# A change to a kernel

A Trainium2 kernel in raw Bass. Each change is traced through the code before it is run; then its result is given, and at the end why.

## The inputs

From the reference program:

~~~python
kernel_name = 'mk_xattn_ffn_d2_seqx_r4_63d3e3'
~~~

The reference program's inputs, by name, type and shape:

~~~text
x: float32 [4, 512, 256]
ctx_1024: float32 [4, 512, 256]
mask_Bx1xSxS2_ik0: int32 [4, 1, 512, 512]
L0_xattn_W_Q: float32 [256, 256]
L0_xattn_W_K: float32 [256, 256]
L0_xattn_W_V: float32 [256, 256]
L0_xattn_W_O: float32 [256, 256]
L0_ffn_ln1_g: float32 [256]
L0_ffn_ln1_b: float32 [256]
L0_ffn_ln2_g: float32 [256]
L0_ffn_ln2_b: float32 [256]
L0_ffn_wq: float32 [256, 256]
L0_ffn_bq: float32 [256]
L0_ffn_wk: float32 [256, 256]
L0_ffn_bk: float32 [256]
L0_ffn_wv: float32 [256, 256]
L0_ffn_bv: float32 [256]
L0_ffn_wo: float32 [256, 256]
L0_ffn_bo: float32 [256]
L0_ffn_gate_w: float32 [256, 8]
L0_ffn_gate_b: float32 [8]
L0_ffn_w1: float32 [8, 256, 1024]
L0_ffn_b1: float32 [8, 1024]
L0_ffn_w2: float32 [8, 1024, 256]
L0_ffn_b2: float32 [8, 256]
L1_xattn_Wq: float32 [256, 256]
L1_xattn_bq: float32 [256]
L1_xattn_Wk: float32 [256, 256]
L1_xattn_bk: float32 [256]
L1_xattn_Wv: float32 [256, 256]
L1_xattn_bv: float32 [256]
L1_xattn_Wo: float32 [256, 256]
L1_xattn_bo: float32 [256]
L1_ffn_Wg: float32 [256, 256]
L1_ffn_bg: float32 [256]
L1_ffn_We: float32 [8, 256, 256]
L1_ffn_be: float32 [8, 256]
~~~

## The kernel

This version passes the check below. Parts that the changes do not touch are left out, as marked.

~~~python
from contextlib import ExitStack
import numpy as np
import concourse.bass as bass
from concourse import mybir
F32 = mybir.dt.float32
BF16 = mybir.dt.bfloat16
I32 = mybir.dt.int32
U32 = mybir.dt.uint32
ALU = mybir.AluOpType
ACT = mybir.ActivationFunctionType
AX = mybir.AxisListType
P = 128
B, S, D, H = 4, 512, 256, 16
# ... lines 14 to 34 left out
    def __init__(self, sem, per, lead=0):
        self.sem, self.per, self.lead = sem, per, lead
    def at(self, i, k=0):
        return i * self.per + (self.lead + k)
# ... lines 39 to 41 left out
class Memory:
    def __init__(self, nc, ctx):
        def sb(name, shape, dt=F32):
            return ctx.enter_context(nc.sbuf_tensor(name, shape, dt))
# ... lines 46 to 105 left out
        self.ps = ctx.enter_context(nc.psum_tensor("ps", [P, 8, 512], F32))
# ... lines 107 to 109 left out
        at = [0]
# ... lines 111 to 123 left out
        at[0] = 0
# ... lines 125 to 134 left out
        at[0] = 0
        self.we = take(self.r1, C * E * D, [C, E, D])
        self.be = take(self.r1, E * D, [E, D])
        at[0] = 0
# ... lines 139 to 146 left out
        at[0] = 0
# ... lines 148 to 154 left out
        at[0] = gate_from
        self.at_row = take(self.r2, NT * P // 2, [NT, P], BF16)
        at[0] = logits_from
        self.at_slot = take(self.r2, NT * 3 * SLOTS // 2, [NT, 3, SLOTS], BF16)
        at[0] = 0
        self.exps = take(self.r2, T * D, [T, D])
        at[0] = gate_from
# ... lines 162 to 167 left out
class Attention:
    def __init__(self, nc, stage, mem, dram, name, w, cross, norms, affine, cols, rows, masked, self_block,
                 fresh, rest, x_first=None, q_loaded=None, acc_stored=None):
        self.fresh, self.rest, self.x_first, self.q_loaded = fresh, rest, x_first, q_loaded
        self.mem, self.dram, self.name = mem, dram, name
        self.w, self.cross, self.norms, self.affine = mem.w[w], cross, norms, affine
# ... lines 174 to 187 left out
        if cross:
# ... lines 189 to 236 left out
def bias_of(a, n):
    at = a.cols["qk"] + (C if not of_query(n) else 0) + n % C
    return a.mem.cols[:, at:at + 1]
def load_stacks(sp, a, b, g):
    for dst, src in ((a.mem.qst[g], a.dram["q"]), (a.mem.kst[g], a.dram["k"])):
# ... lines 242 to 246 left out
    mem = a.mem
# ... lines 248 to 264 left out
    mem = a.mem
# ... lines 266 to 272 left out
        dve.wait_ge(a.s_ps.sem, a.s_ps.at(G, v + 1))
        ins = dve.tensor_reduce(out, mem.ps[:, bank, :], AX.X, ALU.max)
    ins.then_inc(a.s_max.sem, 1)
def load_mask(sp, a, b):
    sp.dma_start(a.mem.mint[:, :, :], a.dram["mask"][b]).then_inc(a.mask_loaded.sem, 16)
def mask_for_maxima(dve, a, b, t):
    if t == 0:
        dve.wait_ge(a.mask_loaded.sem, a.mask_loaded.at(b, 16))
    dve.tensor_scalar(a.mem.mbS[:, t, :], a.mem.mint[:, t, :], 0.0, MASKED, ALU.is_equal,
                      ALU.mult).then_inc(a.mbS_ready.sem, 1)
    dve.wait_ge(a.mbS_ready.sem, a.mbS_ready.at(b, t + 1))
def project_vector(dve, a):
    mem = a.mem
    ps = mem.ps
    last = a.norms - 1
    def statistics_first(b):
        if b:
            dve.wait_ge(a.aggr[0].sem, a.aggr[0].at(b - 1, T))
        for t in range(T):
            dve.bn_stats(mem.stats[:, t, :], mem.x[:, b, t, :]).then_inc(a.stat[0].sem, 1)
        for t in range(T):
            dve.wait_ge(a.stat[0].sem, a.stat[0].at(b, t + 1))
            dve.bn_aggr(mem.mv_in[:, b, t, :], mem.stats[:, t, :]).then_inc(a.aggr[0].sem, 1)
    def normalise_first(b):
        wait_alone(dve, a.scale[0].sem, a.scale[0].at(b, 2), a.passed["dve"])
        if type(b) is not int or b:
            dve.wait_ge(a.hT_ps.sem, a.hT_ps.at(b))
        for t in range(T):
            dve.tensor_scalar(mem.hn[:, t, :], mem.x[:, b, t, :], mem.mv_in[:, b, t, 0:1], mem.rstd_in[:, b, t:t + 1],
                              ALU.subtract, ALU.mult).then_inc(a.first_norm.sem, 1)
    def statistics(b):
        for t in range(T):
            if a.norms == 2:
                dve.wait_ge(a.first_norm.sem, a.first_norm.at(b, t + 1))
            src = mem.x[:, b, t, :] if a.norms == 1 else mem.hn[:, t, :]
            dve.bn_stats(mem.stats[:, t, :], src).then_inc(a.stat[last].sem, 1)
        for t in range(T):
            wait_alone(dve, a.stat[last].sem, a.stat[last].at(b, t + 1), a.passed["dve"])
            dve.bn_aggr(mem.mv[:, t, :], mem.stats[:, t, :]).then_inc(a.aggr[last].sem, 1)
    def normalise(b):
        wait_alone(dve, a.scale[last].sem, a.scale[last].at(b, 2), a.passed["dve"])
        if a.norms == 1 and (type(b) is not int or b):
            dve.wait_ge(a.hT_ps.sem, a.hT_ps.at(b))
        for t in range(T):
            src = mem.x[:, b, t, :] if a.norms == 1 else mem.hn[:, t, :]
            dve.tensor_scalar(mem.hn[:, t, :], src, mem.mv[:, t, 0:1], mem.rstd[:, t:t + 1],
                              ALU.subtract, ALU.mult).then_inc(a.hn_ready.sem, 1)
    def values(b, k):
        dve.wait_ge(a.v_ps.sem, a.v_ps.at(b, k + 1))
        for t in range(2):
            out = mem.v[:, b, :, 2 * k + t, :]
            got = ps[:, 6 + k, t * D:(t + 1) * D].rearrange("p (g d) -> p g d", g=NG)
            if a.rows is None:
                ins = dve.tensor_copy(out, got)
            else:
                row = mem.rows[:, a.rows, :].rearrange("p (g d) -> p g d", g=NG)
                ins = dve.tensor_tensor(out, got, row, ALU.add)
        ins.then_inc(a.v_ready.sem, 1)
    def rest(b, n):
        dve.wait_ge(a.hi.sem, a.hi.at(b, n + 1))
        dve.wait_ge(a.lo.sem, a.lo.at(b, n - 1))
        dve.scalar_tensor_tensor(mem.res[n % 2], ps[:, 2 + n, :], bias_of(a, n), mem.parts[n][:, 0, :],
                                 ALU.add, ALU.subtract).then_inc(a.r1.sem, 1)
    def body(b, ahead):
        if not a.cross:
            if ahead is not None:
                normalise_first(ahead)
                statistics(ahead)
            values(b, 0)
            if ahead is not None:
                normalise(ahead)
            values(b, 1)
        else:
            values(b, 0)
            values(b, 1)
        if ahead is None:
            if a.masked:
                for t in range(T):
                    mask_for_maxima(dve, a, 0, t)
            early_maxima(dve, a, 0)
# ... lines 353 to 361 stand in the diff
    early = B - 1
    def start(before=None):
        if a.x_first is not None:
            dve.wait_ge(*a.x_first)
        if a.norms == 2:
            for b in range(early):
                if b == early - 1:
                    dve.wait_ge(before.x_done.sem, before.x_done.at(early))
                statistics_first(b)
            dve.wait_ge(a.aggr[0].sem, a.aggr[0].at(early))
            normalise_first(0)
        statistics(0)
    def begin():
        normalise(0)
    def rest_of_batches():
        for sem, value in a.rest:
            dve.wait_ge(sem, value)
        if a.norms == 2:
            dve.wait_ge(a.aggr[1].sem, a.aggr[1].at(1))
            for b in range(early, B):
                statistics_first(b)
            dve.wait_ge(a.aggr[0].sem, a.aggr[0].at(B))
        each_batch(dve, body)
    return start, begin, rest_of_batches
def project_gpsimd(pool, a):
    mem = a.mem
    last = a.norms - 1
    def scale_first(b):
        pool.wait_ge(a.aggr[0].sem, a.aggr[0].at(b, T))
        pool.tensor_scalar(mem.var_in[:, b, :], mem.mv_in[:, b, :, 1], EPS, None, ALU.add).then_inc(a.scale[0].sem, 1)
        pool.wait_ge(a.scale[0].sem, a.scale[0].at(b, 1))
        pool.tensor_tensor(mem.rstd_in[:, b, :], mem.var_in[:, b, :], mem.neghalf[:, :], ALU.pow)\
            .then_inc(a.scale[0].sem, 1)
    def scale(b):
        wait_alone(pool, a.aggr[last].sem, a.aggr[last].at(b, T), a.passed["pool"])
        pool.tensor_scalar(mem.var[:, :], mem.mv[:, :, 1], EPS, None, ALU.add).then_inc(a.scale[last].sem, 1)
        pool.wait_ge(a.scale[last].sem, a.scale[last].at(b, 1))
        pool.tensor_tensor(mem.rstd[:, :], mem.var[:, :], mem.neghalf[:, :], ALU.pow).then_inc(a.scale[last].sem, 1)
    def third(b, n):
        pool.wait_ge(a.midp.sem, a.midp.at(b, n + 1))
        pool.tensor_tensor(mem.parts[n][:, 2, :], mem.res[n % 2], mem.parts[n][:, 1, :],
# ... lines 403 to 409 stand in the diff
        for b in range(B - 1):
            scale_first(b)
    scale(0)
    if a.norms == 2:
        scale_first(B - 1)
    if a.fresh:
        ones_beside(pool, a)
    each_batch(pool, body)
def ones_beside(pool, a):
    mem = a.mem
    pool.wait_ge(a.scale[-1].sem, 2)
    for s in range(NG):
        pool.memset(mem.kst[s][ROWS:P, :, :], 1.0).then_inc(a.preset.sem, 1)
    pool.wait_ge(a.preset.sem, NG)
    for g in range(2):
        pool.memset(mem.vg[g][:, :, :, DK + 1:VW], 0.0).then_inc(a.preset.sem, 1)
        pool.memset(mem.vg[g][:, :, :, DK:DK + 1], 1.0).then_inc(a.preset.sem, 1)
def project_scalar(act, a):
    mem = a.mem
    ps = mem.ps
    def tokens(b):
        for c in range(C):
            act.wait_ge(a.hT_ps.sem, a.hT_ps.at(b, c + 1))
            if c == 0:
                act.wait_ge(a.qk_ps.sem, a.qk_ps.at(b))
            if a.affine is None:
                ins = act.activation(mem.hT[:, c, :], ps[:, c, :], ACT.Copy)
            else:
                g, s = a.affine + c, a.affine + C + c
                ins = act.activation(mem.hT[:, c, :], ps[:, c, :], ACT.Identity, bias=mem.cols[:, s:s + 1],
                                     scale=mem.cols[:, g:g + 1])
            ins.then_inc(a.hT_ready.sem, 1)
    def context(b):
        for c in range(C):
            act.wait_ge(a.cT_ps.sem, a.cT_ps.at(b, c + 1))
            if c == 0:
                act.wait_ge(a.qk_ps.sem, a.qk_ps.at(b - 1, C))
            act.activation(mem.cT[:, c, :], ps[:, 6 + c, :], ACT.Copy).then_inc(a.cT_ready.sem, 1)
    def first_part(b, n):
        act.wait_ge(a.qk_ps.sem, a.qk_ps.at(b, n + 1))
        act.wait_ge(a.stored[n].sem, a.stored[n].at(b))
        act.activation(mem.parts[n][:, 0, :], ps[:, 2 + n, :], ACT.Identity, bias=bias_of(a, n))\
           .then_inc(a.hi.sem, 1)
    def second_part(b, n):
        act.wait_ge(a.r1.sem, a.r1.at(b, n + 1))
        act.activation(mem.parts[n][:, 1, :], mem.res[n % 2], ACT.Copy).then_inc(a.midp.sem, 1)
    def body(b, ahead):
        if a.cross and ahead is None:
            tokens(b)
        for n in range(QK + 1):
            if n == QK - 1 and not a.cross and ahead is not None:
                tokens(ahead)
            if n < QK:
                first_part(b, n)
            if n >= 1:
                second_part(b, n - 1)
            if a.cross and ahead is not None:
                if n == 0:
                    tokens(b)
                if n == QK - 2:
                    context(ahead)
    def begin():
        act.sem_inc(a.hT_ready.sem, a.hT_ready.lead)
        if a.cross:
            act.sem_inc(a.cT_ready.sem, a.cT_ready.lead)
        if a.cross:
            context(0)
        else:
            tokens(0)
    return begin, lambda: each_batch(act, body)
def project_tensor(pe, a):
    mem = a.mem
    ps = mem.ps
    kv = mem.cT if a.cross else mem.hT
    def turn_tokens(b):
        pe.wait_ge(a.hT_ready.sem, a.hT_ready.at(b))
        pe.wait_ge(a.hn_ready.sem, a.hn_ready.at(b, T))
        for c in range(C):
            for t in range(T):
                ins = pe.transpose(ps[:, c, t * P:(t + 1) * P], mem.hn[:, t, c * P:(c + 1) * P], mem.ident[:, :])
# ... lines 490 to 498 left out
    def body(b, ahead):
        if a.cross:
            if ahead is None:
# ... lines 502 to 512 left out
        for n in range(QK):
            if ahead is None and n < UNITS // EACH:
# ... lines 515 to 525 left out
            if a.cross and ahead is not None:
                if n == 0:
                    turn_tokens(b)
                if n == QK - 2:
                    turn_context(ahead)
            if n == QK - 2 and not a.cross and ahead is not None:
                turn_tokens(ahead)
    def begin():
        if a.cross:
# ... lines 535 to 538 left out
        if a.cross:
# ... lines 540 to 543 left out
def project_sync(sp, a):
    mem = a.mem
    def context(b):
        if a.cross:
            sp.wait_ge(a.cT_ps.sem, a.cT_ps.at(b))
            sp.dma_start(mem.cin[:, :, :], a.dram["ctx"][b]).then_inc(a.c_loaded.sem, 16)
    def parts(b, n):
        half = slice((n % C) * P, (n % C + 1) * P)
        out = a.dram["q" if of_query(n) else "k"][b, half, :, :]
# ... lines 553 to 612 left out
def attend_sync(sp, a, meanwhile, then=None):
    mem = a.mem
# ... lines 615 to 618 left out
    def body(b, first, last):
        for g in range(NG):
            G = NG * b + g
            ahead = (b, g + 2) if g < 2 else (b + 1, g - 2)
            if not (last and g >= 2):
                if not (first and g < 2):
                    sp.wait_ge(a.st_ps.sem, a.st_ps.at(G - 1))
                load_stacks(sp, a, *ahead)
# ... lines 627 to 635 left out
    def store(b):
        for k in range(2):
            sp.wait_ge(a.acc_ready.sem, a.acc_ready.at(b, k + 1))
            sp.dma_start(a.dram["acc"][b, :, 2 * k:2 * k + 2, :], mem.total_x[:, 2 * k:2 * k + 2, :])\
# ... lines 640 to 656 left out
    mem = a.mem
# ... lines 658 to 670 left out
    mem = a.mem
# ... lines 672 to 688 left out
    mem = a.mem
# ... lines 690 to 743 left out
    mem = a.mem
# ... lines 745 to 888 left out
    mem = a.mem
# ... lines 890 to 973 left out
class Mixture:
    def __init__(self, nc, stage, mem, dram, name, affine, gate_width, row, hidden, b2, weights, loads,
                 x_done, space, acc_stored, gathered, earlier, scattered=None, fetched=None):
        self.mem, self.dram, self.name, self.affine = mem, dram, name, affine
# ... lines 978 to 1020 left out
        self.x_ready = sig("x_ready", 1)
        if hidden is None:
            self.out_stored = sig("out_stored", 16)
def gate_vector(dve, m):
    mem = m.mem
    ps = mem.ps
    def statistics(b):
        if b:
            dve.wait_ge(m.aggr.sem, m.aggr.at(b - 1, T))
        for t in range(T):
            dve.bn_stats(mem.stats[:, t, :], mem.x[:, b, t, :]).then_inc(m.stat.sem, 1)
        for t in range(T):
            dve.wait_ge(m.stat.sem, m.stat.at(b, t + 1))
            dve.bn_aggr(mem.mv_g[:, b, t, :], mem.stats[:, t, :]).then_inc(m.aggr.sem, 1)
# ... lines 1035 to 1062 left out
    def start(before):
        dve.sem_inc(m.logit.sem, m.logit.lead)
        for b in range(early):
            if b == early - 1:
                dve.wait_ge(before.x_done.sem, before.x_done.at(early))
            statistics(b)
# ... lines 1069 to 1073 left out
    def rest_of_batches():
        for b in range(early, B):
            statistics(b)
# ... lines 1077 to 1083 left out
    mem = m.mem
# ... lines 1085 to 1090 left out
    mem = m.mem
# ... lines 1092 to 1124 left out
    mem = m.mem
# ... lines 1126 to 1154 left out
    mem = m.mem
# ... lines 1156 to 1210 left out
    mem = m.mem
# ... lines 1212 to 1240 left out
def expert_gpsimd(pool, m, done=()):
    mem = m.mem
    def gather(s):
        if s >= DEPTH:
            pool.wait_ge(m.tx_ps.sem, m.tx_ps.at(s - DEPTH, 1))
        pool.indirect_dma_start(mem.xg[s % DEPTH], None, m.dram["rows"],
# ... lines 1247 to 1253 left out
        for sem in (*stage.used, *stage.passed.values()):
            pool.sem_clear(sem)
    if m.hidden is None:
# ... lines 1257 to 1259 left out
        for t in range(NT):
            pool.indirect_dma_start(mem.yg[:, t, :], None, m.dram["slots"],
# ... lines 1262 to 1265 left out
    for s in range(SLOTS):
# ... lines 1267 to 1269 left out
        pool.indirect_dma_start(m.dram["y"], bass.IndirectOffsetOnAxis(ap=mem.target[:, s:s + 1], axis=0),
# ... lines 1271 to 1273 left out
    mem = m.mem
# ... lines 1275 to 1312 left out
    mem = m.mem
# ... lines 1314 to 1340 left out
def expert_tensor(pe, m):
    mem = m.mem
# ... lines 1343 to 1389 left out
    def body(s, j, i):
        if j == 0:
            held.clear()
        ahead = 0
        if m.hidden is not None:
            ahead = 1
# ... lines 1396 to 1401 left out
        if j < DEPTH - 1 and follows(s, ahead + 1):
            expert(s + ahead + 1, j + ahead + 1)
# ... lines 1404 to 1416 left out
def combine_sync(sp, m, out, loaded, next_loads, meanwhile=None):
    mem = m.mem
    rows = m.dram["rows"].rearrange("(b t p) d -> b p t d", b=B, t=T)
# ... lines 1420 to 1427 left out
    if m.hidden is not None:
        for b in range(B):
            sp.dma_start(mem.x[:, b, :, :], m.dram["acc"][b]).then_inc(m.acc_loaded.sem, 16)
# ... lines 1431 to 1433 left out
    if m.hidden is not None:
        all_stored(sp, m)
        y = m.dram["y"].rearrange("(b t p) d -> b p t d", b=B, t=T)
        for b in range(B):
            sp.dma_start(mem.yg[:, b * T:(b + 1) * T, :], y[b]).then_inc(m.fetched[b].sem, 16)
    else:
        def store(s, j, i):
            sp.wait_ge(m.y_ready.sem, m.y_ready.at(s, 1))
            sp.dma_start(m.dram["slots"][bass.ds(s * P, P), :], mem.y[j]).then_inc(m.stored[j].sem, 16)
        each_slot(sp, store)
    if out is not None:
        for b in range(B):
            sp.wait_ge(m.x_ready.sem, b + 1)
            sp.dma_start(out[b].rearrange("(t p) d -> p t d", p=P), mem.x[:, b, :, :]).then_inc(m.out_stored.sem, 16)
        sp.wait_ge(m.out_stored.sem, 16 * B)
def combine_vector(dve, m, between=()):
    mem = m.mem
    if m.hidden is not None:
        dve.wait_ge(m.acc_loaded.sem, 16 * B)
    for b in range(B):
        dve.wait_ge(m.fetched[b].sem, m.fetched[b].at(1))
        if m.hidden is not None:
            ins = dve.tensor_tensor(mem.x[:, b, :, :], mem.x[:, b, :, :], mem.yg[:, b * T:(b + 1) * T, :], ALU.add)
        else:
            for t in range(T):
                ins = dve.scalar_tensor_tensor(mem.x[:, b, t, :], mem.yg[:, b * T + t, :], mem.prob[:, b, t:t + 1],
                                               mem.x[:, b, t, :], ALU.mult, ALU.add)
        ins.then_inc(m.x_ready.sem, 1)
        if b < len(between):
            if b == 0:
                dve.wait_ge(m.x_ready.sem, 1)
            between[b]()
WA, WB, WC = 0, 1, 0
def program(nc, x, ctx_in, mask, wa, wb, wc, cols, rows, b1c, b2, gate0, w1, w2, gate1, we, be, out):
    dram = {
        "ctx": ctx_in.rearrange("b (t p) d -> b p t d", p=P),
        "mask": mask.rearrange("b o (t p) k -> b p (o t) k", p=P),
        "q": nc.dram_tensor("q_parts", (B, D, TERMS, S), BF16, kind="Internal").ap(),
        "k": nc.dram_tensor("k_parts", (B, D, TERMS, S), BF16, kind="Internal").ap(),
        "acc": nc.dram_tensor("residual", (B, P, T, D), F32, kind="Internal").ap(),
        "rows": nc.dram_tensor("token_rows", (NT * P, D), F32, kind="Internal").ap(),
        "slots": nc.dram_tensor("slot_rows", (SLOTS * P, D), F32, kind="Internal").ap(),
        "y": nc.dram_tensor("expert_rows", (NT * P, D), F32, kind="Internal").ap(),
    }
    with ExitStack() as ctx:
        mem = Memory(nc, ctx)
        x_first, x_rest, weights_a, weights_qo, loaded, setup, acc_stored = (ctx.enter_context(nc.semaphore(n)) for n in (
            "x_first", "x_rest", "weights_a", "weights_qo", "loaded", "setup", "acc_stored"))
        weights = [ctx.enter_context(nc.semaphore(f"weights{i}")) for i in range(2)]
        gathered, scattered, fetched = ([ctx.enter_context(nc.semaphore(f"{what}{j}")) for j in range(n)] for what, n in (
            ("gathered", DEPTH), ("scattered", DEPTH), ("me1_fetched", B)))
        tokens = [(mem.x[:, b, :, :], x[b].rearrange("(t p) d -> p t d", p=P)) for b in range(B)]
        first = [(mem.rows[:, :, :], rows[0]), (mem.b1c[:, :], b1c), (mem.w[WB][:, :, :, :], wb),
                 (mem.gate[:, :, 0:E], gate0)]
        second = [(mem.w[WC][:, :, :, :], wc), (mem.gate[:, :, :], gate1), (mem.rows[:, :, :], rows[1])]
        def load_first(sp):
            sp.dma_start(mem.cols[:, :], cols).then_inc(weights_a, 16)
            sp.dma_start(mem.w[WA][:, 1:3, :, :], wa[:, 1:3, :, :]).then_inc(weights_a, 16)
            for i in (0, 3):
                sp.dma_start(mem.w[WA][:, i, :, :], wa[:, i, :, :]).then_inc(weights_qo, 16)
        def load_tokens(sp):
            for b in range(1, B):
                sp.dma_start(*tokens[b]).then_inc(x_rest, 16)
        def constants(pool):
            pool.memset(mem.neghalf[:, :], -0.5).then_inc(setup, 1)
            pool.memset(mem.ident[:, :], 0.0).then_inc(setup, 1)
            pool.memset(mem.identb[:, :], 0.0).then_inc(setup, 1)
            pool.memset(mem.ones[:, :], 1.0).then_inc(setup, 1)
            pool.memset(mem.tri[:, :], 1.0).then_inc(setup, 1)
            pool.memset(mem.onehot[:, NT, :], 0.0).then_inc(setup, 1)
            pool.iota(mem.count_i[:, :], [[1, P]], base=0, channel_multiplier=0).then_inc(setup, 1)
            pool.iota(mem.number_i[:, :], [[1, 1]], base=0, channel_multiplier=1).then_inc(setup, 1)
            pool.wait_ge(setup, 8)
            for eye in (mem.ident, mem.identb):
                pool.affine_select(out=eye[:, :], in_=eye[:, :], compare_op=ALU.not_equal, fill=1.0, base=0,
                                   pattern=[[-1, P]], channel_multiplier=1).then_inc(setup, 1)
            pool.affine_select(out=mem.tri[:, :], in_=mem.tri[:, :], compare_op=ALU.is_gt, fill=0.0, base=0,
                               pattern=[[1, P]], channel_multiplier=-1).then_inc(setup, 1)
            pool.tensor_copy(mem.count[:, :], mem.count_i[:, :]).then_inc(setup, 1)
            pool.tensor_copy(mem.number[:, :], mem.number_i[:, :]).then_inc(setup, 1)
        def other_loads(sp, b, g):
            if type(b) is int and b == 0:
                dst, src = first[g]
                sp.dma_start(dst, src).then_inc(loaded, 16)
        def first_weights(sp, b, g):
            G = NG * b + g
            sp.dma_start(mem.w1.rearrange("p c e f -> p (c e) f")[:, G, :],
                         w1.rearrange("p c e f -> p (c e) f")[:, G, :]).then_inc(weights[0], 16)
        def all_weights(sp, b, g):
            G = NG * b + g
            sp.dma_start(mem.we.rearrange("p c e d -> p (c e) d")[:, G, :],
                         we.rearrange("p c e d -> p (c e) d")[:, G, :]).then_inc(weights[1], 16)
            if type(b) is int and b == 0:
                some = slice(g * E // NG, (g + 1) * E // NG)
                sp.dma_start(mem.be[:, some, :], be[:, some, :]).then_inc(weights[1], 16)
        pieces = [(mem.b2, b2)] + [(mem.w2[:, f, :, :], w2[:, f, :, :]) for f in range(FT)]
        layer0, layer1 = (loaded, 16 * len(first)), (loaded, 16 * (len(first) + len(second)))
        with ExitStack() as again:
            xa0 = Attention(nc, again, mem, dram, "xa0", WA, True, 1, None, {"qk": 0}, None, True, False, True,
                            ((x_rest, 16 * (B - 1)), (weights_a, 32)), (x_first, 16), (weights_qo, 32))
            sa0 = Attention(nc, again, mem, dram, "sa0", WB, False, 2, 12, {"qk": 4}, 0, False, True, False,
                            (layer0,), acc_stored=acc_stored)
# ... lines 1536 to 1542 stand in the diff
            @block.sync
            def _(sp):
                sp.dma_start(*tokens[0]).then_inc(x_first, 16)
                begin, rest = project_sync(sp, xa0)
                begin()
                load_first(sp)
                load_tokens(sp)
                rest()
                attend_sync(sp, xa0, other_loads)
                begin, rest = project_sync(sp, sa0)
                begin()
                rest()
                attend_sync(sp, sa0, first_weights, lambda: last_weights(sp, me0))
                begin, rest = project_sync(sp, xa1)
                combine_sync(sp, me0, None, loaded, second, begin)
                rest()
                attend_sync(sp, xa1, all_weights)
                combine_sync(sp, me1, out, loaded, ())
            @block.gpsimd
            def _(pool):
                constants(pool)
                project_gpsimd(pool, xa0)
                attend_gpsimd(pool, xa0)
                project_gpsimd(pool, sa0)
                attend_gpsimd(pool, sa0)
                gate_gpsimd(pool, me0)
                expert_gpsimd(pool, me0, (xa0, sa0))
                project_gpsimd(pool, xa1)
                attend_gpsimd(pool, xa1)
                gate_gpsimd(pool, me1)
                expert_gpsimd(pool, me1)
            @block.scalar
            def _(act):
                begin, rest = project_scalar(act, xa0)
                begin()
                act.wait_ge(weights_a, 32)
                rest()
                begin, rest = project_scalar(act, sa0)
                attend_scalar(act, xa0, begin)
                rest()
                begin, rest = gate_scalar(act, me0)
                attend_scalar(act, sa0, begin)
                rest()
                expert_scalar(act, me0)
                begin, rest = project_scalar(act, xa1)
                begin()
                rest()
                begin, rest = gate_scalar(act, me1)
                attend_scalar(act, xa1, begin)
                rest()
                expert_scalar(act, me1)
            @block.vector
            def _(dve):
                def last_values(a):
                    dve.wait_ge(a.vg_ready.sem, a.vg_ready.at(B * NG))
                start, begin, rest = project_vector(dve, xa0)
                start()
                begin()
                rest()
                start, begin, rest = project_vector(dve, sa0)
                attend_vector(dve, xa0, lambda: (start(xa0), begin()))
                rest()
                start, begin, between, rest = gate_vector(dve, me0)
                attend_vector(dve, sa0, lambda: (start(sa0), last_values(sa0), begin()), between)
                rest()
                route_vector(dve, me0)
                expert_vector(dve, me0)
                start, begin, rest = project_vector(dve, xa1)
                combine_vector(dve, me0, (start, begin))
                rest()
                start, begin, between, rest = gate_vector(dve, me1)
                attend_vector(dve, xa1, lambda: (start(xa1), last_values(xa1), begin()), between)
                rest()
                route_vector(dve, me1)
                expert_vector(dve, me1)
                combine_vector(dve, me1)
            @block.tensor
            def _(pe):
                pe.wait_ge(setup, 13)
                begin, rest = project_tensor(pe, xa0)
# ... lines 1623 to 1629 left out
                begin, rest = gate_tensor(pe, me0)
                attend_tensor(pe, sa0, begin)
                rest()
                route_tensor(pe, me0)
                expert_tensor(pe, me0)
                begin, rest = project_tensor(pe, xa1)
                begin()
                pe.wait_ge(*layer1)
                rest()
                begin, rest = gate_tensor(pe, me1)
                attend_tensor(pe, xa1, begin)
# ... lines 1641 to 1643 left out
def kernel(**inputs):
# ... lines 1645 to 1657 left out
    arrays = {
        "x": a["x"], "ctx": a["ctx_1024"], "mask": a["mask_Bx1xSxS2_ik0"],
# ... lines 1660 to 1684 left out
~~~

## The check

Each version is built for the chip and then run in the instruction-level simulator with its race detector on. The run must end, and the outputs must be finite and agree with the reference within bounds. A version can fail by a data race, a semaphore race, a deadlock, NaN or inf, wrong values, a read of memory that it has not written, or a refusal by the build. The simulator fills memory that was never written with NaN and refuses most reads of bytes that still belong to an earlier tile.

## Change 1, to the kernel above

~~~diff
--- before.py
+++ after.py
@@ -353,9 +353,9 @@
         for n in range(QK):
             rest(b, n)
             if a.cross and ahead is not None:
+                if n == 0:
+                    statistics(ahead)
                 if n == 1:
-                    statistics(ahead)
-                if n == 2:
                     normalise(ahead)
             if ahead is None and n + 1 < UNITS // EACH:
                 early_maxima(dve, a, n + 1)
@@ -403,7 +403,7 @@
                            ALU.subtract).then_inc(a.lo.sem, 1)
     def body(b, ahead):
         for n in range(QK):
-            if n == (1 if a.cross else 0) and ahead is not None:
+            if n == 0 and ahead is not None:
                 scale(ahead)
             third(b, n)
     if a.norms == 2:
@@ -1536,7 +1536,8 @@
             me0 = Mixture(nc, ctx, mem, dram, "me0", 16, E, 4, F, mem.b2,
                           (weights[0], 16 * (C * E + len(pieces))), pieces,
                           sa0.x_done, (sa0.pv.sem, sa0.pv.at(B * NG)), sa0.acc_stored, gathered, 0, scattered=scattered)
-        xa1 = Attention(nc, ctx, mem, dram, "xa1", WC, True, 1, None, {"qk": 8}, 2, False, False, True, (layer1,))
+        xa1 = Attention(nc, ctx, mem, dram, "xa1", WC, True, 1, None, {"qk": 8}, 2, False, False, True,
+                        (layer1, (me0.x_ready.sem, me0.x_ready.at(B))))
         me1 = Mixture(nc, ctx, mem, dram, "me1", None, D, 4, None, mem.be, (weights[1], 16 * (C * E + NG)), (),
                       xa1.x_done, None, None, gathered, 1, fetched=fetched)
         with nc.Block() as block:
~~~

### Trace

1. Hunks in order.
 - `project_vector.body`: for a cross layer with `ahead`, `statistics(ahead)` moves from after `rest(b, 1)` to after `rest(b, 0)`, and `normalise(ahead)` from after `rest(b, 2)` to after `rest(b, 1)`. It touches `mem.stats`, `mem.mv`, `mem.hn`, `mem.x`, and the stat, aggr, scale and hn_ready semaphores.
 - `project_gpsimd.body`: cross `scale(ahead)` moves from before `third(b, 1)` to before `third(b, 0)`. It touches `mem.var`, `mem.rstd`, aggr and scale.
 - `program`: `xa1.rest` gains `(me0.x_ready.sem, me0.x_ready.at(B))`, waited on the vector queue.

2. Can the three engines block each other? First trip, b=0, ahead=1.
 - Vector: `values(0,0)`, `values(0,1)`, `rest(0,0)`, `statistics(1)`, `rest(0,1)`, `normalise(1)`, `rest(0,2)`, `rest(0,3)` (QK is taken as 2C = 4 from `n % C`, D=256, P=128).
 - Pool: `scale(1)`, then `third(0,0)` and the rest.
 - `rest(b,n)` waits `a.lo.at(b, n - 1)`. For n=0 that is one short of the previous batches' total; for n=1 it is exactly that total; for n=2 it needs `third(b,0)`.
 - So `rest(0,0)` and `rest(0,1)` need no third of batch 0. `statistics(1)` raises aggr, pool runs `scale(1)`, vector passes `normalise(1)`, pool reaches `third(0,0)`, and `rest(0,2)` proceeds. No cycle there.

3. Middle trip, b=1, ahead=2: `rest(1,0)` needs thirds 0 to 2 of batch 0 and `rest(1,1)` needs all four. Pool issues all four before `scale(2)`. The waits on `v_ps` cannot newly depend on `third(1,0)`, since `values` already stood ahead of the `rest(1,0)` that `third(1,0)` needs through `r1` and `midp`. Last trip, b=3, has `ahead` None, so the moved calls are not made on either engine.

4. Does `normalise(ahead)` now wait on `a.hT_ps.at(b)`, with its b equal to ahead, too early? The scalar queue issues `first_part(b,0)`, then `tokens(b)`, then `first_part(b,1)`. `tokens(b)` waits `hT_ps.at(b, c + 1)` for both c. `rest(b,1)` waits `hi.at(b, 2)`, which comes after `tokens(b)`. So all transposes of batch b have finished before `normalise(ahead)` is reached. That wait is already met, and it also protects `mem.hn` from being overwritten while the transposes read it.

5. Is `mem.mv` overwritten while `normalise(b)` still reads it? The old place had a cross-engine chain: hn_ready, transposes, `tokens(b)`, `hi.at(b,2)`, `rest(b,1)`. The new place comes before `rest(b,1)`, so that chain is lost. What remains is that each `bn_aggr` waits `a.stat[last].at(b, t + 1)`, raised by a `bn_stats` issued after `normalise(b)` on the same queue. The Trainium skill's PSUM page says VectorE queues are strict FIFO. The kernel itself relies on a later completion covering earlier ones: in `values` only the second write carries `then_inc`. The stat wait therefore covers the reads of `mv`.

6. `mem.rstd` has the same question across engines: pool's `pow` for ahead writes what `normalise(b)` reads. Pool first waits `aggr.at(ahead, T)`; those increments come from instructions after `normalise(b)` and after stat waits that cover it. Ordered.

7. `mem.stats`: `bn_stats(ahead)` overwrites what `bn_aggr` of batch b read. `normalise(b)` earlier waited `scale.at(b, 2)`, which pool raises only after `aggr.at(b, T)`. Ordered. The same chain covers pool's read of `mv[:, :, 1]`. `mem.var` is overwritten after the previous `pow`, through scale to `normalise(b)` to aggr and back to pool.

8. Are the rows of `mem.x` present at the earlier read? For xa0, `rest_of_batches` first waits x_rest for 48, which is three loads of 16. For xa1, `combine_vector` writes x and increments x_ready once per batch. The Trainium skill's VectorE page warns that same-engine read-after-write needs a semaphore, and the new wait provides it: 4 increments against `at(4)`. The definition of `sig` is left out; `combine_sync` waits `b + 1` on x_ready in printed code, consistent with no lead. All four are issued before `rest()`, as `between` runs only `start` and `begin` inside the combine, so the wait cannot hang.

9. Names and clears: `me0` is bound before `xa1`, and `x_ready` is set before the `hidden` test. me0 is entered on `ctx`, while the clears cover `(xa0, sa0)` only, so x_ready is neither reused nor cleared. aggr, scale and hn_ready keep one incrementing engine and unchanged counts. `wait_alone` is left out, but its number of calls per batch does not change.

10. Weighing: no cycle and no unordered access appears. The riskiest new access is the earlier overwrite of `mv` and `rstd`, closed by the stat wait before `bn_aggr` and by pool's `aggr.at(b, T)` wait. The second is `mem.x[:, 1]` in xa1, closed by the added x_ready wait. The forecast is a pass.

Verdict before the run: it passes the check (chance of passing: 88 in 100).

### Result

The version passed the check.

## Why change 1 passed

A near version failed with a data race:

~~~text
RaceCondition: Single-core race (core 0)
READ(x) without proper synchronization with prior op WRITE(x) which is DVE instruction #1463, but this READ is only synchronized with DVE instructions through #1462.
Prior Instruction I-9159 : DVE TensorTensor wait:S[me0_fetched1]>=16 out=[dt.float32@x_set+1024:[[4096, 128], [1, 1024]]] in=[dt.float32@x_set+1024:[[4096, 128], [1, 1024]], dt.float32@r2_set+1024:[[24576, 128], [1, 1024]]] op=AluOpType.add  update:S[me0_x_ready]++1
Current Instruction I-9223 : DVE BNStats out=[dt.float32@stats_set:[[24, 128], [1, 6]]] in=[dt.float32@x_set:R[DVE_tmp_9230][[4096, 128], [1, 256]]]  update:S[xa1_stat0]++1
~~~

From that version to this one:

~~~diff
--- before.py
+++ after.py
@@ -1537,5 +1537,6 @@
                           (weights[0], 16 * (C * E + len(pieces))), pieces,
                           sa0.x_done, (sa0.pv.sem, sa0.pv.at(B * NG)), sa0.acc_stored, gathered, 0, scattered=scattered)
-        xa1 = Attention(nc, ctx, mem, dram, "xa1", WC, True, 1, None, {"qk": 8}, 2, False, False, True, (layer1,))
+        xa1 = Attention(nc, ctx, mem, dram, "xa1", WC, True, 1, None, {"qk": 8}, 2, False, False, True,
+                        (layer1, (me0.x_ready.sem, me0.x_ready.at(B))))
         me1 = Mixture(nc, ctx, mem, dram, "me1", None, D, 4, None, mem.be, (weights[1], 16 * (C * E + NG)), (),
                       xa1.x_done, None, None, gathered, 1, fetched=fetched)
~~~

The weakest place was `statistics(ahead)` in xa1, which now follows `rest(b, 0)`. On the first trip it reads batch 1 of `mem.x`, which `combine_vector` wrote on the same engine.

In the kernel before Change 1 a chain covered that write. `begin`, which is `normalise(0)`, is issued after batch 1's add. The transposes wait for `hn_ready`, `tokens(0)` for `hT_ps`, and `rest(0, 1)` waits `hi.at(0, 2)`, raised after `tokens(0)`. On `hi` the new place has waited only for `hi.at(0, 1)`, raised by `first_part(0, 0)` before `tokens(0)`.

The near version shows the gap. I-9159 is the add at `x_set+1024` that raises `me0_x_ready`. I-9223 is the BNStats that raises `xa1_stat0`, ordered only through #1462, while the add is #1463. The only differing lines give `xa1` the entry `(me0.x_ready.sem, me0.x_ready.at(B))`, which `for sem, value in a.rest` waits on before `each_batch`. All four adds are then complete.

The deciding rule, that a read after a write of the same bytes on VectorE needs a wait or an explicit drain, is the one the message applies. The VectorE skill page says that AWS's compiler treats such a read as needing a semaphore, though one intervening VectorE operation also removed the stale reads measured there. The chip itself was not run.

The trace in hindsight. Step 8 decided it: it cites the read-after-write rule and closes the `mem.x` read with the added wait. It does not say what protected that read before, the chain through `hi.at(0, 2)`; step 5 describes that chain, but for `mem.mv`. Step 10 ranks `mv` and `rstd` above `mem.x`, while the near version broke at `mem.x`.

Steps 2 and 3 rest on left-out lines for QK and `each_batch`, step 4 on the partly printed `turn_tokens`, step 8 on `sig`, and step 9 on `wait_alone`. The simulator's pass settles the doubts over a cycle, the value awaited on `x_ready`, and the order of `mv`, `rstd` and `stats` there; it settles nothing about the chip.

To carry over. When a VectorE read is moved earlier past a wait, trace which writes that wait ordered through other engines, a write by VectorE itself included, and find the wait or explicit drain that still orders each of them.
